# Layer-normed causal cross-attention, then a ternary-weight quantized gated feed-forward block

A Trainium2 kernel in raw Bass, and a series of changes to it. Each change is traced through the code, then its result is given.

The kernel handles 896 tokens as seven tiles of 128 and runs attention as eight units of two batches each. All five engines have their own instruction stream, and the work is laid out in slots: PE transposes and multiplies, ACT and DVE read PSUM, Pool computes layer-norm factors, widened keys and rounding. Miscellaneous PE results go through four PSUM banks in the order of `misc_no`: `misc_written` counts finished writes, and `misc_read[n % NB]` counts finished reads of each bank; `read_misc` picks that semaphore by its local `n` when its last copy is issued. `take_bank` holds PE until the previous job of that bank has been read, and `wait_read` lets any engine wait for a given job. Constants are built by Pool and counted in `const_ready`, while `link` makes Pool wait for its own previous instruction.

## The inputs

The reference program's inputs, by name, type and shape:

~~~text
x: float32 [16, 56, 256]
ctx_512: float32 [16, 1500, 64]
L0_xattn_Wq: float32 [256, 256]
L0_xattn_Wkv_expand: float32 [512, 64]
L0_xattn_Wout: float32 [256, 256]
L0_ffn_w_gate: float32 [1024, 256]
L0_ffn_w_up: float32 [1024, 256]
L0_ffn_w_down: float32 [256, 1024]
~~~

## The kernel

This version passes the check below. Parts that the changes do not touch are left out, as marked.

~~~python
from contextlib import ExitStack
from concourse import mybir
F32, BF16, F16 = mybir.dt.float32, mybir.dt.bfloat16, mybir.dt.float16
ALU = mybir.AluOpType
ACT = mybir.ActivationFunctionType
AX_X = mybir.AxisListType.X
P = 128
EPS = 1e-5
NEG = -3.0e38
MAGIC = 1.5 * 2.0 ** 23
CODED = MAGIC + 0x4600
NT_SLOT0 = 8
GU0 = NT_SLOT0
HT0 = GU0 + 2
DN0 = HT0 + 1
OP_SLOTS = [3, 4, 5, 6, 7, 8, 9]
AMAX_SLOTS = [4, 5, 6, 7, 8, 10, 11]
XQ_SLOTS = [5, 6, 7, 8, 10, 12, 13]
LN1_SLOTS = {-1: [1, 2], 0: [3], 1: [4], 2: [5], 3: [6]}
ABS_SLOTS = {(1, 'vector'): [0], (2, 'scalar'): [1], (3, 'scalar'): [2]}
MEAN_SLOTS = [2, 3, 4]
ROUND_SLOTS = [3, 3, 4, 4, 5, 5]
SIGN_SLOTS = [4, 4, 5, 5, 6, 6]
WARM_PRODUCTS = 9
WARM_MORE = {('wkvT', 1): 3, ('ctxT', 0): 1}
X_PARTS = [(0, 1), (1, 3), (3, 7)]
SYNC_LOADS = ['x0', 'ctx0', 'ctx1', 'x1', 'x2', 'f0', 'wo0', 'f1', 'f2']
ACT_LOADS = ['wkv0', 'ctx2', 'ctx3', 'wq0', 'tables']
K_FIRST, K_REST, K_ALL = (0, 1), (1, 4), (0, 4)
MISC_JOBS = {-1: [('wkvT', 0), ('wkvT', 1), ('ctxT', 0), ('wqT', 0), ('k', 0, K_FIRST, (0, 1)), ('xT', 0), ('q', 0, 1), ('ctxT', 1)],
             0: [('xT', 1), ('k', 0, K_REST, (0,)), ('k', 1, K_ALL, (0,)), ('k', 0, K_REST, (1,)), ('k', 1, K_ALL, (1,)),
                 ('q', 1, 2), ('v', 0), ('v', 2)],
             1: [('xT', 2), ('xT', 3), ('q', 2, 4)],
             2: [('v', 1), ('v', 3)],
             3: [('woT', 0), ('xT', 4), ('xT', 5), ('q', 4, 6)],
             4: [('xT', 6)],
             5: [('q', 6, 8)]}
VECTOR_READS = [('wkvT', 1), ('ctxT', 0), ('k', 0, K_FIRST, (0, 1)), ('k', 0, K_REST, (1,)), ('k', 1, K_ALL, (1,))]
SUB_BEHIND = {0: 2, 1: 2}
WIDE = [('k', 0, K_FIRST, (0, 1)), ('k', 0, K_REST, (0,)), ('k', 0, K_REST, (1,))]
KEY_GROUPS = [[], [(0, 2), (2, 4)]]
WIDENINGS = {2: [(1, 0, 0), (1, 1, 0)],
             3: [(1, 0, 1), (1, 1, 1)]}
ROUNDER = [('gpsimd', 'gpsimd'), ('gpsimd', 'gpsimd'), ('gpsimd', 'gpsimd'), ('gpsimd', 'gpsimd'), ('gpsimd', 'gpsimd'),
           ('gpsimd', 'gpsimd'), ('vector', 'gpsimd')]
FINISHER = ['gpsimd', 'gpsimd', 'gpsimd', 'gpsimd', 'gpsimd', 'vector', 'vector']
def xattn_ffn(nc, x, ctx_512, wq, wkv, wout, w_gate, w_up, w_down, out):
    B, S, C = x.shape
    L = ctx_512.shape[2]
    I = w_gate.shape[0]
    HD = 16
    R = 3
    NB = 4
    NH = C // HD
    T = B * S
    NT = T // P
    HALVES = C // P
    NP = B // 2
    PJ = NP // 2
    Q = 64
    RH = Q // HD
    HV = HD + 1
    CT = 2 * 2 * S
    KT = PJ * 2 * S
    VB = 4
    NC8 = I // P
    GC = 512
    NG = I // GC
    HC = GC // P
    WN = I * C
    WF = WN // P
    PIECE = 1024
    NPIECE = WF // PIECE
    SCALE = float(HD) ** -0.5
    assert T % P == 0 and S <= Q and HALVES == 2 and NG == 2 and KT <= 512 and NT == 7 and L == Q and NP == GU0
    SLOTS = DN0 + NT
    OP_AT = {s: t for t, s in enumerate(OP_SLOTS)}
    AMAX_AT = {s: t for t, s in enumerate(AMAX_SLOTS)}
# ... lines 79 to 81 left out
    DV = 1
    assert [t for s in sorted(LN1_SLOTS) for t in LN1_SLOTS[s]] == list(range(DV, NT)) and max(LN1_SLOTS) <= OP_SLOTS[0]
    K_JOBS = [job for s in sorted(MISC_JOBS) for job in MISC_JOBS[s] if job[0] == "k"]
    Q_JOBS = [job for s in sorted(MISC_JOBS) for job in MISC_JOBS[s] if job[0] == "q"]
# ... lines 86 to 90 left out
    def ht_halves(t):
        return [("ht", t, 0), ("ht", t, 1)] if t == NT - 1 else [("ht", t, None)]
    misc_no = {job: n for n, job in enumerate(misc[-1])}
    for s in range(SLOTS):
# ... lines 95 to 101 left out
        for job in at_jobs + tr_jobs + misc[s] + op_jobs + pv_jobs + at_last + ht_jobs + dn_jobs:
            misc_no[job] = len(misc_no)
    def reader(job):
        return "vector" if job in VECTOR_READS else "scalar"
    with ExitStack() as ctx:
        def sb(name, shape, dt=F32):
            return ctx.enter_context(nc.sbuf_tensor(name, shape, dt))
        def sem(name):
            return ctx.enter_context(nc.semaphore(name))
# ... lines 111 to 166 left out
        SC = ctx.enter_context(nc.psum_tensor("sc", [P, 4, 512], F32))
        MI = [ctx.enter_context(nc.psum_tensor(f"bank{i}", [P, 512], F32)) for i in range(NB)]
# ... lines 169 to 201 left out
        def rounded(t, c):
            e = ROUNDER[t][c]
            return hint_ready[e, c], sum(ROUNDER[i][c] == e for i in range(t + 1))
        def wait_read(eng, *jobs):
            for bank in range(NB):
                counts = [misc_no[j] // NB + 1 for j in jobs if misc_no[j] % NB == bank]
                if counts:
                    eng.wait_ge(misc_read[bank], max(counts))
        def misc_read_at(job):
            return misc_read[misc_no[job] % NB], misc_no[job] // NB + 1
        def finished(t):
            if FINISHER[t] == "vector":
                return misc_read_at(("dn", t))
            return o_ready, FINISHER[:t + 1].count("gpsimd")
        CONSTS = ["ident", "minus_half", "head_mask", "sel", "causal", "ident_h"]
        def const(eng, name):
            eng.wait_ge(const_ready, CONSTS.index(name) + 1)
        def x_part(t):
            return next(i for i, (a, b) in enumerate(X_PARTS) if a <= t < b)
        def widen(eng, ops, c, hf, g):
            j0, j1 = KEY_GROUPS[c][g]
            cols = slice(2 * S * j0, 2 * S * j1)
            n = 2 * S * (j1 - j0)
            const(eng, "head_mask")
            wait_read(eng, *[job for job in K_JOBS if job[1] == c and job[2][0] <= j0 < job[2][1] and hf in job[3]])
            ops.tensor_tensor(k_wide[:, c, hf, :, cols], kT[:, c, hf, None, cols].to_broadcast([P, RH, n]),
                              head_mask[:, 0:RH, None].to_broadcast([P, RH, n]),
                              ALU.mult).then_inc(kw_ready[c][g], 1)
        x_v = x.rearrange("b s c -> (b s) c").rearrange("(t p) c -> p t c", p=P)
        out_v = out.rearrange("b s c -> (b s) c").rearrange("(t p) c -> p t c", p=P)
        def round_h(eng, ops, engine, t, c):
            if ROUNDER[t][c] != engine:
                return
            eng.wait_ge(r_ready, t + 1)
            if t >= 2:
                eng.wait_ge(misc_written, misc_no[("ht", t - 2, None)] + 1)
            ops.tensor_scalar(h_int[:, t % 2, c, :], h_sb[:, t % 3, GC * c:GC * c + GC], r_tok[:, 1, t:t + 1], CODED,
                              ALU.mult, ALU.add).then_inc(hint_ready[engine, c], 1)
        block = ctx.enter_context(nc.Block())
        def load(eng, name):
            kind, i = (name[:-1], int(name[-1])) if name[-1].isdigit() else (name, 0)
            if kind == "x":
                a, b = X_PARTS[i]
                eng.dma_start(x_sb[:, a:b, :], x_v[:, a:b, :]).then_inc(x_in[i], 16)
            elif kind == "ctx":
                eng.dma_start(ctx_sb[S // 2 * i:S // 2 * i + S // 2, :, :],
                              ctx_512[i::4, 0:S, :].rearrange("b (k e) l -> k b (e l)", e=2)).then_inc(ctx_in, 16)
            elif kind == "wkv":
                eng.dma_start(wkv_sb[:, :, :], wkv.rearrange("(p o) c -> p o c", o=4)).then_inc(wkv_in, 16)
            elif kind == "wq":
                eng.dma_start(wq_sb[:, :, :], wq.rearrange("(o p) c -> p o c", p=P)).then_inc(wq_in, 16)
            elif kind == "wo":
                eng.dma_start(wo_sb[:, :, :], wout.rearrange("(o p) c -> p o c", p=P)).then_inc(wo_in, 16)
            else:
                w = (w_gate, w_up, w_down)[i]
                eng.dma_start(wf_sb[:, i, :].rearrange("p (a c) -> p a c", c=w.shape[1]),
                              w.rearrange("(a p) c -> p a c", p=P)).then_inc(wf_in[i], 16)
        def read_misc(eng, copy, job):
            n = misc_no[job]
            kind, i = job[0], job[1]
            bank = MI[n % NB]
            eng.wait_ge(misc_written, n + 1)
            if kind == "wkvT":
                last = copy(wkvT[:, :].rearrange("l (p o) -> l o p", o=4)[:, 2 * i:2 * i + 2, :],
                            bank[:, 0:2 * P].rearrange("l (o p) -> l o p", o=2))
            elif kind == "ctxT":
                last = copy(ctxT[:, KT // 2 * i:KT // 2 * i + KT // 2].rearrange("l (k e) -> l e k", e=2),
                            bank[:, 0:KT // 2].rearrange("l (e k) -> l e k", e=2))
            elif kind == "k" and job in WIDE and reader(job) == "scalar":
                const(eng, "head_mask")
                (j0, j1), (hf,) = job[2:]
                for h in range(RH):
                    last = nc.scalar.activation(k_wide[:, i, hf, h, 2 * S * j0:2 * S * j1], bank[:, 0:2 * S * (j1 - j0)],
                                                ACT.Copy, scale=head_mask[:, h:h + 1])
            elif kind == "k" and job in WIDE:
                const(eng, "head_mask")
                (j0, j1), hfs = job[2:]
                width = 2 * S * (j1 - j0)
                for hf in job[3]:
                    last = nc.vector.tensor_tensor(k_wide[:, i, hf, :, 2 * S * j0:2 * S * j1],
                                                   bank[:, None, width * (hf - hfs[0]):width * (hf - hfs[0]) + width].to_broadcast([P, RH, width]),
                                                   head_mask[:, 0:RH, None].to_broadcast([P, RH, width]), ALU.mult)
            elif kind == "k":
                (j0, j1), hfs = job[2:]
                width = 2 * S * (j1 - j0)
                last = copy(kT[:, i, hfs[0]:hfs[-1] + 1, 2 * S * j0:2 * S * j1],
                            bank[:, 0:len(hfs) * width].rearrange("p (i k) -> p i k", i=len(hfs)))
            elif kind in ("wqT", "woT"):
                last = copy((wqT if kind == "wqT" else woT)[:, :, :],
                            bank[:, :].rearrange("p (i o) -> p i o", i=HALVES))
            elif kind == "xT":
                last = copy(xnT[:, :, P * i:P * i + P], bank[:, 0:C].rearrange("p (i o) -> p i o", i=HALVES))
            elif kind == "q":
                p0, p1 = job[1:]
                last = copy(qT[:, :, 2 * p0:2 * p1, 0:S],
                            bank[:, 0:2 * CT * (p1 - p0) // 2].rearrange("p (i b q) -> p i b q", i=HALVES, q=S), scale=SCALE)
            elif kind == "v":
                eng.wait_ge(pads_ready, 1)
                for par in range(2):
                    last = copy(v_wide[:, VB * i:VB * i + VB, :, HV * par:HV * par + HD],
                                bank[:, :].rearrange("p (b h d) -> p b h d", b=VB, d=HD),
                                scale=parity_mask[:, par:par + 1])
            elif kind == "mean":
                last = copy(w_scale[:, i:i + 1], bank[:, 0:1], bias=EPS)
            elif kind == "tr":
                if i >= 2:
                    eng.wait_ge(misc_written, misc_no[("pv", i - 2)] + 1)
                n0 = 4 * 2 * S * job[2]
                last = nc.scalar.activation(pT[:, i % 2, n0:n0 + 4 * 2 * S].rearrange("p (m b q) -> p m b q", m=4, b=2),
# ... lines 311 to 317 left out
            elif kind == "ht":
                if i >= 2:
                    eng.wait_ge(misc_written, misc_no[("dn", i - 2)] + 1)
                c0, c1 = (0, NC8) if job[2] is None else (HC * job[2], HC * job[2] + HC)
                codes = bank[:, :].bitcast(F16)[:, 0:P * (c1 - c0)]
# ... lines 323 to 338 left out
        def _(pool):
            def done(ins):
                ins.then_inc(const_ready, 1)
            def diagonal(ap, base, cols):
                return nc.gpsimd.affine_select(out=ap, in_=ap, compare_op=ALU.not_equal, fill=1.0, base=base,
                                               pattern=[[-1, cols]], channel_multiplier=1)
            own = sem("pool_chain")
            n = [0]
            def link(ins):
                n[0] += 1
                ins.then_inc(own, 1)
                pool.wait_ge(own, n[0])
            link(nc.gpsimd.memset(ident[:, :], 0.0))
            done(diagonal(ident[:, :], 0, P))
            done(nc.gpsimd.memset(minus_half[:, :], -0.5))
            link(nc.gpsimd.memset(head_mask[:, :], 1.0))
            link(nc.gpsimd.affine_select(out=head_mask[:, :], in_=head_mask[:, :], compare_op=ALU.is_ge, fill=0.0,
                                         base=0, pattern=[[-HD, 2 * RH]], channel_multiplier=1))
            link(nc.gpsimd.affine_select(out=head_mask[:, :], in_=head_mask[:, :], compare_op=ALU.is_ge, fill=0.0,
                                         base=HD - 1, pattern=[[HD, 2 * RH]], channel_multiplier=-1))
            done(nc.gpsimd.tensor_tensor(head_mask[:, 0:RH], head_mask[:, 0:RH], head_mask[:, RH:2 * RH], ALU.add))
            link(nc.gpsimd.memset(sel[:, :], 0.0))
            link(diagonal(sel[:, :], 0, Q))
            done(diagonal(sel[:, :], -Q, Q))
            link(nc.gpsimd.memset(causal[:, :], 0.0))
            link(nc.gpsimd.affine_select(out=causal[0:Q, :], in_=causal[0:Q, :], compare_op=ALU.is_ge, fill=NEG,
                                         base=0, pattern=[[-1, S]], channel_multiplier=1))
            done(nc.gpsimd.affine_select(out=causal[Q:, :], in_=causal[Q:, :], compare_op=ALU.is_ge, fill=NEG,
                                         base=0, pattern=[[-1, S]], channel_multiplier=1))
            const(pool, "causal")
            link(nc.gpsimd.memset(ident_h[:, :], 0.0))
            done(diagonal(ident_h[:, :], 0, P))
            def moments_to_factors(i):
                pool.wait_ge(mv_ready, i + 1)
                nc.gpsimd.tensor_scalar(veps[:, i:i + 1], mv[:, i:i + 1, 1], 1.0, EPS,
                                        ALU.mult, ALU.add).then_inc(veps_ready, 1)
                nc.gpsimd.tensor_scalar(negm[:, i:i + 1], mv[:, i:i + 1, 0], -1.0, 1.0,
                                        ALU.mult, ALU.mult).then_inc(negm_ready, 1)
            def power(i):
                pool.wait_ge(veps_ready, i + 1 - DV)
                nc.gpsimd.tensor_tensor(rstd[:, i:i + 1], veps[:, i:i + 1], minus_half[:, 0:1],
                                        ALU.pow).then_inc(rstd_ready, 1)
            def normalise(i, t, dst, ready):
                pool.wait_ge(negm_ready, i + 1 - DV)
                pool.wait_ge(rstd_ready, i + 1 - DV)
                nc.gpsimd.tensor_scalar(dst, x_sb[:, t, :], negm[:, i:i + 1], rstd[:, i:i + 1],
                                        ALU.add, ALU.mult).then_inc(ready, 1)
            def first_layer_norm(s):
                for t in LN1_SLOTS.get(s, []):
                    moments_to_factors(t)
                    power(t)
                    if t >= 4:
                        pool.wait_ge(misc_written, misc_no[("xT", t - 4)] + 1)
                    normalise(t, t, xn_sb[:, t % 4, :], xn_ready)
            for t in range(DV):
                pool.wait_ge(veps_first, t + 1)
                nc.gpsimd.tensor_tensor(rstd[:, t:t + 1], veps[:, t:t + 1], minus_half[:, 0:1],
                                        ALU.pow).then_inc(rstd_first, 1)
            first_layer_norm(-1)
            def widen_k(s):
                for c, hf, g in WIDENINGS.get(s, []):
                    widen(pool, nc.gpsimd, c, hf, g)
            def second_variance(s):
                if s in OP_AT:
                    moments_to_factors(NT + OP_AT[s])
            def second_rstd(s):
                if s in OP_AT:
                    power(NT + OP_AT[s])
            def second_layer_norm(s):
                if s in OP_AT:
                    t = OP_AT[s]
                    if t >= 2:
                        pool.wait_ge(y_amax_ready, t - 1)
                        pool.wait_ge(yint_ready, t - 1)
                    normalise(NT + t, t, y_sb[:, t % 2, :], yn_ready)
            def round_tokens(s):
                if s in AMAX_AT:
                    t = AMAX_AT[s]
                    pool.wait_ge(y_ready, t + 1)
                    if t >= 2:
                        pool.wait_ge(misc_written, misc_no[("xqT", t - 2)] + 1)
                    nc.gpsimd.tensor_scalar(y_int[:, t % 2, :], y_sb[:, t % 2, :], r_tok[:, 0, t:t + 1], CODED,
                                            ALU.mult, ALU.add).then_inc(yint_ready, 1)
            def round_weights(s):
                for i in range(3 * NPIECE):
                    if s == ROUND_SLOTS[i]:
                        w, c = divmod(i, NPIECE)
                        pool.wait_ge(w_inv_ready, w + 1)
                        piece = wf_sb[:, w, PIECE * c:PIECE * c + PIECE]
                        nc.gpsimd.tensor_scalar(piece, piece, w_inv[:, w:w + 1], MAGIC, ALU.mult,
                                                ALU.add).then_inc(w_int_ready, 1)
            def round_gated(s, c):
                t = s - GU0
                if 0 <= t < NT:
                    round_h(pool, nc.gpsimd, "gpsimd", t, c)
            def add_residual(s):
                t = s - DN0
                if 0 <= t < NT and FINISHER[t] != "vector":
                    wait_read(pool, ("dn", t))
                    nc.gpsimd.tensor_tensor(o_sb[:, t, :], o_sb[:, t, :], x_sb[:, t, :],
                                            ALU.add).then_inc(o_ready, 1)
# ... lines 440 to 456 left out
        def _(act):
            def load_tables(function):
                nc.scalar.activation(table_out[:, :], table_in[:, :], function)
            for name in ACT_LOADS:
# ... lines 461 to 463 left out
                else:
                    load(act, name)
            def copy(dst, src, scale=1.0, bias=0.0):
                return nc.scalar.activation(dst, src, ACT.Copy, scale=scale, bias=bias)
            for job in misc[-1]:
                if reader(job) == "scalar":
                    read_misc(act, copy, job)
            def read_misc_banks(s, first, last):
                jobs = [job for job in misc[s] if reader(job) == "scalar"]
                for job in jobs[first:last]:
                    read_misc(act, copy, job)
            def read_attention(u):
                if 0 <= u < NP:
                    read_misc(act, copy, ("aT", u))
            def exponentials(s):
                u = s - 1
                if 0 <= u < NP:
                    read_misc(act, copy, ("tr", u, 0))
                    read_misc(act, copy, ("tr", u, 1))
                if u == NP - 1:
                    load_tables(ACT.Silu)
            def sum_magnitudes(s):
                for w in ABS_SLOTS.get((s, "scalar"), []):
                    act.wait_ge(wf_in[w], 16)
                    nc.scalar.activation(tern[:, w, :], wf_sb[:, w, :], ACT.Abs,
                                         accum_out=asum[:, w:w + 1]).then_inc(asum_ready[w], 1)
            def ternary_signs(s):
                for i in range(3 * NPIECE):
                    if s == SIGN_SLOTS[i]:
                        act.wait_ge(w_int_ready, i + 1)
                        w, c = divmod(i, NPIECE)
                        cols = slice(PIECE * c, PIECE * c + PIECE)
                        nc.scalar.activation(tern[:, w, cols], wf_sb[:, w, cols], ACT.Sign,
                                             bias=minus_magic[:, :]).then_inc(tern_ready, 1)
            def silu_gate(s, c):
                t = s - GU0
                if 0 <= t < NT:
                    act.wait_ge(gu_scale_ready, t + 1)
                    j = 4 * t + 2 * c
                    act.wait_ge(gu_written, j + 1)
                    if t >= 2:
                        act.wait_ge(h_ready, NG * (t - 2) + c + 1)
                    nc.scalar.activation(g_sb[:, t % 2, GC * c:GC * c + GC], SC[:, j % 4, :], ACT.Silu,
                                         scale=s_out[:, 0, t:t + 1]).then_inc(silu_ready, 1)
            def read_gated(s):
                if 0 <= s - HT0 < NT:
                    read_misc(act, copy, ht_halves(s - HT0)[0])
            def scale_down_product(s):
                t = s - DN0
                if 0 <= t < NT and FINISHER[t] != "vector":
                    n = misc_no[("dn", t)]
                    act.wait_ge(misc_written, n + 1)
                    act.wait_ge(dn_scale_ready, t + 1)
                    nc.scalar.activation(o_sb[:, t, :], MI[n % NB][:, 0:C], ACT.Copy,
                                         scale=s_out[:, 2, t:t + 1]).then_inc(misc_read[n % NB], 1)
            for s in range(NT_SLOT0):
                read_attention(s - 2)
# ... lines 521 to 536 left out
        def _(dve):
            def copy(dst, src, scale=None, bias=None):
                if bias is not None:
                    return nc.vector.tensor_scalar(dst, src, 1.0 if scale is None else scale, bias, ALU.mult, ALU.add)
                if scale is not None:
                    return nc.vector.tensor_scalar(dst, src, scale, 1.0, ALU.mult, ALU.mult)
                return nc.vector.tensor_copy(dst, src)
# ... lines 544 to 555 left out
            def ln1_moments(first, last):
                for t in range(first, last):
                    dve.wait_ge(x_in[x_part(t)], 16)
                    nc.vector.bn_stats(stats[:, t, :], x_sb[:, t, :]).then_inc(stats_ready, 1)
                for t in range(first, last):
                    dve.wait_ge(stats_ready, t + 1)
                    nc.vector.bn_aggr(mv[:, t, :], stats[:, t, :]).then_inc(mv_ready, 1)
            def scores_of(u):
                b = 2 * (u % 2)
                return SC[:, b:b + 2, 0:2 * CT].rearrange("p r (h k) -> p r h k", k=S)
            for t in range(DV):
                ln1_moments(t, t + 1)
                dve.wait_ge(mv_ready, t + 1)
                nc.vector.tensor_scalar(veps[:, t:t + 1], mv[:, t, 1:2], 1.0, EPS,
                                        ALU.mult, ALU.add).then_inc(veps_first, 1)
            for t in range(DV):
                dve.wait_ge(rstd_first, t + 1)
                nc.vector.tensor_scalar(xn_sb[:, t, :], x_sb[:, t, :], mv[:, t, 0:1], rstd[:, t:t + 1],
                                        ALU.subtract, ALU.mult).then_inc(xn_first, 1)
            for job in misc[-1]:
                if reader(job) == "vector":
# ... lines 577 to 580 left out
            def read_misc_banks(s, first, last):
                jobs = [job for job in misc[s] if reader(job) == "vector"]
                for job in jobs[first:last]:
                    read_misc(dve, copy, job)
            def sum_magnitudes(s):
                for w in ABS_SLOTS.get((s, "vector"), []):
                    dve.wait_ge(wf_in[w], 16)
                    nc.vector.tensor_reduce(asum[:, w:w + 1], wf_sb[:, w, :], axis=AX_X, op=ALU.add,
                                            apply_absolute_value=True).then_inc(asum_ready[w], 1)
            def score_maxima(s):
                u = s
                if u < NP:
                    dve.wait_ge(scores_written, u + 1)
                    nc.vector.tensor_reduce(mx[:, u % R, :].rearrange("p (r h) -> p r h", r=2), scores_of(u), axis=AX_X,
                                            op=ALU.max).then_inc(max_ready, 1)
# ... lines 596 to 606 left out
            def divide_by_sums(u):
                if 0 <= u < NP:
                    n = misc_no[("pv", u)]
                    sums = MI[n % NB][:, 0:NH * HV].rearrange("p (h d) -> p h d", h=NH)
                    dve.wait_ge(misc_written, n + 1)
                    nc.vector.reciprocal(rden[:, u % 2, :, None], sums[:, :, HD:HV]).then_inc(rden_ready, 1)
                    dve.wait_ge(rden_ready, u + 1)
                    if u >= 2:
                        dve.wait_ge(misc_written, misc_no[("aT", u - 2)] + 1)
                    nc.vector.tensor_tensor(attn[:, u % 2, :].rearrange("p (h d) -> p h d", h=NH), sums[:, :, 0:HD],
                                            rden[:, u % 2, :, None].to_broadcast([P, NH, HD]),
                                            ALU.mult).then_inc(misc_read[n % NB], 1)
            def first_moments(s):
                for t in LN1_SLOTS.get(s, []):
                    ln1_moments(t, t + 1)
            def add_attention(s):
                if s in OP_AT:
                    t = OP_AT[s]
                    n = misc_no[("op", t)]
                    dve.wait_ge(misc_written, n + 1)
                    nc.vector.tensor_tensor(x_sb[:, t, :], MI[n % NB][:, 0:C], x_sb[:, t, :],
                                            ALU.add).then_inc(misc_read[n % NB], 1)
            def second_stats(s):
                if s in OP_AT:
                    t = OP_AT[s]
                    wait_read(dve, ("op", t))
                    nc.vector.bn_stats(stats[:, NT + t, :], x_sb[:, t, :]).then_inc(stats_ready, 1)
            def second_moments(s):
                if s in OP_AT:
                    t = OP_AT[s]
                    dve.wait_ge(stats_ready, NT + t + 1)
                    nc.vector.bn_aggr(mv[:, NT + t, :], stats[:, NT + t, :]).then_inc(mv_ready, 1)
            def token_maxima(s):
                if s in AMAX_AT:
                    t = AMAX_AT[s]
                    dve.wait_ge(yn_ready, t + 1)
                    nc.vector.tensor_reduce(amax[:, 0, t:t + 1], y_sb[:, t % 2, :], axis=AX_X, op=ALU.max,
                                            apply_absolute_value=True).then_inc(y_amax_ready, 1)
            def token_scales(s):
                if s in AMAX_AT:
                    t = AMAX_AT[s]
                    dve.wait_ge(y_amax_ready, t + 1)
                    nc.vector.tensor_scalar(s_tok[:, 0, t:t + 1], amax[:, 0, t:t + 1], 1.0 / 127.0, EPS,
                                            ALU.mult, ALU.add).then_inc(y_scale_ready, 1)
            def invert_token_scales(s):
                if s in AMAX_AT:
                    t = AMAX_AT[s]
                    dve.wait_ge(y_scale_ready, t + 1)
                    nc.vector.reciprocal(r_tok[:, 0, t:t + 1], s_tok[:, 0, t:t + 1]).then_inc(y_ready, 1)
            def gate_up_scales(s):
                if s in AMAX_AT:
                    t = AMAX_AT[s]
                    dve.wait_ge(y_scale_ready, t + 1)
                    wait_read(dve, ("mean", 0), ("mean", 1))
                    nc.vector.tensor_tensor(s_out[:, 0:2, t], w_scale[:, 0:2], s_tok[:, 0, t:t + 1].to_broadcast([P, 2]),
                                            ALU.mult).then_inc(gu_scale_ready, 1)
            def invert_weight_scale(s):
                for w in range(3):
                    if s == MEAN_SLOTS[w]:
                        wait_read(dve, ("mean", w))
                        nc.vector.reciprocal(w_inv[:, w:w + 1], w_scale[:, w:w + 1]).then_inc(w_inv_ready, 1)
            def gate_times_up(s, c):
                t = s - GU0
                if 0 <= t < NT:
                    j = 4 * t + 2 * c + 1
                    cols = slice(GC * c, GC * c + GC)
                    dve.wait_ge(gu_written, j + 1)
                    dve.wait_ge(silu_ready, NG * t + c + 1)
                    if t >= 3:
                        dve.wait_ge(*rounded(t - 3, c))
                    nc.vector.scalar_tensor_tensor(h_sb[:, t % 3, cols], SC[:, j % 4, :], s_out[:, 1, t:t + 1],
                                                   g_sb[:, t % 2, cols], ALU.mult, ALU.mult).then_inc(h_ready, 1)
            def gated_maxima(s):
                t = s - GU0
                if 0 <= t < NT:
                    dve.wait_ge(h_ready, NG * (t + 1))
                    nc.vector.tensor_reduce(amax[:, 1, t:t + 1], h_sb[:, t % 3, :], axis=AX_X, op=ALU.max,
                                            apply_absolute_value=True).then_inc(h_amax_ready, 1)
            def gated_scales(s):
                t = s - GU0
                if 0 <= t < NT:
                    dve.wait_ge(h_amax_ready, t + 1)
                    nc.vector.tensor_scalar(s_tok[:, 1, t:t + 1], amax[:, 1, t:t + 1], 1.0 / 127.0, EPS,
                                            ALU.mult, ALU.add).then_inc(h_scale_ready, 1)
            def invert_gated_scales(s):
                t = s - GU0
                if 0 <= t < NT:
                    dve.wait_ge(h_scale_ready, t + 1)
                    nc.vector.reciprocal(r_tok[:, 1, t:t + 1], s_tok[:, 1, t:t + 1]).then_inc(r_ready, 1)
                    wait_read(dve, ("mean", 2))
                    nc.vector.tensor_tensor(s_out[:, 2, t:t + 1], s_tok[:, 1, t:t + 1], w_scale[:, 2:3],
                                            ALU.mult).then_inc(dn_scale_ready, 1)
            def round_gated(s, c):
                t = s - GU0
                if 0 <= t < NT:
                    round_h(dve, nc.vector, "vector", t, c)
            def read_last_gated(s):
                if s - HT0 == NT - 1:
                    read_misc(dve, copy, ("ht", NT - 1, 1))
            def add_down_product(s):
                t = s - DN0
                if 0 <= t < NT:
                    if FINISHER[t] != "vector":
                        return
                    n = misc_no[("dn", t)]
                    dve.wait_ge(misc_written, n + 1)
                    dve.wait_ge(dn_scale_ready, t + 1)
                    nc.vector.scalar_tensor_tensor(o_sb[:, t, :], MI[n % NB][:, 0:C], s_out[:, 2, t:t + 1],
                                                   x_sb[:, t, :], ALU.mult, ALU.add).then_inc(misc_read[n % NB], 1)
            for s in range(NT_SLOT0):
                divide_by_sums(s - 2)
# ... lines 718 to 754 left out
        def _(pe):
            def mm(*a, **k):
                return nc.tensor.matmul(*a, **k)
            def take_bank(job):
                n = misc_no[job]
                if n >= NB:
                    pe.wait_ge(misc_read[n % NB], n // NB)
                return MI[n % NB]
            def write_values(i):
                jobs = [("v", i), ("v", i + 2)]
                assert misc_no[jobs[1]] == misc_no[jobs[0]] + 1
                wait_read(pe, ("wkvT", 0), ("wkvT", 1), ("ctxT", 0), ("ctxT", 1))
                pe.wait_ge(pads_ready, 1)
                both = [take_bank(job) for job in jobs]
                wv = wkvT[:, C:2 * C].rearrange("l (h e d) -> l e h d", e=2, d=HD)
                for b in range(VB):
                    c0 = S * (VB * i + b)
                    for half in range(2):
                        rows = slice(Q * half, Q * half + Q)
                        for par in range(2):
                            last = mm(both[half][Q * par:Q * par + Q, P * b:P * b + P], ctxT[rows, c0:c0 + Q],
                                      wv[rows, par, :, :], start=True, stop=True)
                            if b == VB - 1 and par == 1:
                                last.then_inc(misc_written, 1)
            def write_misc(job):
                kind, i = job[0], job[1]
                if kind == "v":
                    if i < 2:
                        write_values(i)
                    return
                bank = take_bank(job)
                if kind == "wkvT":
                    const(pe, "ident")
                    pe.wait_ge(wkv_in, 16)
                    for o in range(2):
                        for c in range(2):
                            last = mm(bank[Q * c:Q * c + Q, P * o:P * o + P], wkv_sb[:, 2 * i + o, :], ident[:, :],
                                      start=True, stop=True)
                elif kind == "ctxT":
                    pe.wait_ge(ctx_in, 64)
                    for e in range(2):
                        for c in range(2):
                            last = mm(bank[Q * c:Q * c + Q, 2 * S * e:2 * S * e + 2 * S],
                                      ctx_sb[:, 2 * c + i, L * e:L * e + L], ident[0:2 * S, 0:2 * S], start=True, stop=True)
                elif kind == "k":
                    rows = slice(Q * i, Q * i + Q)
                    (j0, j1), hfs = job[2:]
                    n = 2 * S * (j1 - j0)
                    wait_read(pe, ("wkvT", 0), ("wkvT", 1), ("ctxT", 0), *[("ctxT", 1)] * (j1 > 2))
                    for k, hf in enumerate(hfs):
                        last = mm(bank[:, n * k:n * k + n], wkvT[rows, P * hf:P * hf + P],
                                  ctxT[rows, 2 * S * j0:2 * S * j1], start=True, stop=True)
                elif kind in ("wqT", "woT"):
                    pe.wait_ge(wq_in if kind == "wqT" else wo_in, 16)
                    w = wq_sb if kind == "wqT" else wo_sb
                    for a in range(HALVES):
                        for o in range(HALVES):
                            last = nc.tensor.transpose(bank[:, C * a + P * o:C * a + P * o + P],
                                                       w[:, o, P * a:P * a + P], ident[:, :])
                elif kind == "xT":
                    if i < DV:
                        pe.wait_ge(xn_first, i + 1)
                    else:
                        pe.wait_ge(xn_ready, i + 1 - DV)
                    for a in range(HALVES):
                        last = nc.tensor.transpose(bank[:, P * a:P * a + P], xn_sb[:, i % 4, P * a:P * a + P],
                                                   ident[:, :])
                elif kind == "q":
                    p0, p1 = job[1:]
                    n = 2 * S * (p1 - p0)
                    t = (2 * S * p1 - 1) // P
                    wait_read(pe, ("wqT", 0), *[("xT", n) for n in range(t + 1)])
                    for o in range(HALVES):
                        for a in range(HALVES):
# ... lines 829 to 834 left out
                elif kind == "xqT":
                    pe.wait_ge(yint_ready, i + 1)
                    const(pe, "ident_h")
                    codes = y_int[:, i % 2, :].bitcast(F16)
                    for a in range(HALVES):
                        last = nc.tensor.transpose(bank[:, :].bitcast(F16)[:, P * a:P * a + P],
                                                   codes[:, 2 * P * a:2 * P * a + 2 * P:2], ident_h[:, :])
                last.then_inc(misc_written, 1)
            def scores(s):
                u = s
                if u >= NP:
                    return
                c, j = divmod(u, PJ)
                b = 2 * (u % 2)
                if u >= 2:
                    pe.wait_ge(sub_ready, u - 1)
                if u == 0:
                    const(pe, "causal")
                    pe.wait_ge(pads_ready, 1)
                wait_read(pe, *[job for job in Q_JOBS if job[1] == u])
                wait_read(pe, *[job for job in WIDE if job[1] == c and job[2][0] <= j < job[2][1]])
                for g, (j0, _) in enumerate(KEY_GROUPS[c]):
                    if j0 == j:
                        pe.wait_ge(kw_ready[c][g], sum(cg == (c, g) for ws in WIDENINGS.values() for cg in [(w[0], w[2]) for w in ws]))
                for r in range(2):
                    rows = slice(Q * r, Q * r + Q)
                    for par in range(2):
                        out_ = SC[Q * par:Q * par + Q, b + r, 0:2 * CT].rearrange("p (h k) -> p h k", k=S)
                        mm(out_, sel[rows, :], causal[rows, None, :].to_broadcast([Q, 2 * RH, S]), start=True, stop=False)
                for hf in range(HALVES):
                    for r in range(2):
                        rows = slice(Q * r, Q * r + Q)
                        for par in range(2):
                            c0 = S * (2 * j + par)
                            out_ = SC[Q * par:Q * par + Q, b + r, CT * hf:CT * hf + CT]
                            last = mm(out_.rearrange("p (h k) -> p h k", k=S), qT[rows, hf, 2 * u + par, :],
                                      k_wide[rows, c, hf, :, c0:c0 + S], start=False, stop=(hf == HALVES - 1))
                last.then_inc(scores_written, 1)
            def transpose_scores(s):
# ... lines 874 to 897 left out
            def transpose_attention(u):
                if 0 <= u < NP:
                    bank = take_bank(("aT", u))
                    wait_read(pe, ("pv", u))
                    for a in range(HALVES):
                        last = nc.tensor.transpose(bank[:, P * a:P * a + P], attn[:, u % 2, P * a:P * a + P], ident[:, :])
                    last.then_inc(misc_written, 1)
# ... lines 905 to 921 left out
            def warm_up(n):
                for _ in range(n):
                    mm(SC[:, 3, :], warm[:, 0:P], warm[:, :], start=True, stop=True)
# ... lines 925 to 929 left out
            def misc_products(s):
                for job in misc[s]:
                    write_misc(job)
            def output_projection(s):
                if s in OP_AT:
                    t = OP_AT[s]
                    need = (P * (t + 1) - 1) // (2 * S)
                    bank = take_bank(("op", t))
                    wait_read(pe, ("woT", 0), *[("aT", u) for u in range(need + 1)])
                    for a in range(HALVES):
                        last = mm(bank[:, 0:C], attnT[:, a, P * t:P * t + P], woT[:, a, :],
                                  start=(a == 0), stop=(a == HALVES - 1))
                    last.then_inc(misc_written, 1)
# ... lines 943 to 989 left out
_INS = ["x", "ctx_512", "L0_xattn_Wq", "L0_xattn_Wkv_expand", "L0_xattn_Wout",
        "L0_ffn_w_gate", "L0_ffn_w_up", "L0_ffn_w_down"]
_OUTS = [((16, 56, 256), "float32")]
def kernel(**inputs):
# ... lines 994 to 999 left out
    for name in _INS:
        a = _np.ascontiguousarray(inputs[name])
        arrays[f"in_{name}_dram"] = a
        args.append(nc.dram_tensor(f"in_{name}_dram", a.shape, _mybir.dt.from_np(a.dtype), kind="ExternalInput").ap())
    for i, (shape, dtype) in enumerate(_OUTS):
        dt = _mybir.dt.from_np(_np.dtype(dtype))
        args.append(nc.dram_tensor(f"out_{i}_dram", shape, dt, kind="ExternalOutput").ap())
# ... lines 1007 to 1010 left out
~~~

## The check

Each version is built for the chip and then run in the instruction-level simulator with its race detector on. The run must end, and the outputs must be finite and agree with the reference within bounds. A version can fail by a data race (a PSUM bank conflict among them), a semaphore race, a deadlock, NaN or inf, wrong values, a read of memory that it has not written, or a refusal by the build. The simulator fills memory that was never written with NaN and refuses most reads of bytes that still belong to an earlier tile.

## Change 1, to the kernel above

~~~diff
--- before.py
+++ after.py
@@ -240,6 +240,9 @@
         block = ctx.enter_context(nc.Block())
         def load(eng, name):
             kind, i = (name[:-1], int(name[-1])) if name[-1].isdigit() else (name, 0)
+            if kind == "hold":
+                eng.wait_ge(wkv_in, 16)
+                return
             if kind == "x":
                 a, b = X_PARTS[i]
                 eng.dma_start(x_sb[:, a:b, :], x_v[:, a:b, :]).then_inc(x_in[i], 16)
@@ -262,8 +265,7 @@
             bank = MI[n % NB]
             eng.wait_ge(misc_written, n + 1)
             if kind == "wkvT":
-                last = copy(wkvT[:, :].rearrange("l (p o) -> l o p", o=4)[:, 2 * i:2 * i + 2, :],
-                            bank[:, 0:2 * P].rearrange("l (o p) -> l o p", o=2))
+                last = copy(wkvT[:, C * i:C * i + C], bank[:, 0:C])
             elif kind == "ctxT":
                 last = copy(ctxT[:, KT // 2 * i:KT // 2 * i + KT // 2].rearrange("l (k e) -> l e k", e=2),
                             bank[:, 0:KT // 2].rearrange("l (e k) -> l e k", e=2))
@@ -366,8 +368,6 @@
             done(nc.gpsimd.affine_select(out=causal[Q:, :], in_=causal[Q:, :], compare_op=ALU.is_ge, fill=NEG,
                                          base=0, pattern=[[-1, S]], channel_multiplier=1))
             const(pool, "causal")
-            link(nc.gpsimd.memset(ident_h[:, :], 0.0))
-            done(diagonal(ident_h[:, :], 0, P))
             def moments_to_factors(i):
                 pool.wait_ge(mv_ready, i + 1)
                 nc.gpsimd.tensor_scalar(veps[:, i:i + 1], mv[:, i:i + 1, 1], 1.0, EPS,
@@ -394,6 +394,8 @@
                 pool.wait_ge(veps_first, t + 1)
                 nc.gpsimd.tensor_tensor(rstd[:, t:t + 1], veps[:, t:t + 1], minus_half[:, 0:1],
                                         ALU.pow).then_inc(rstd_first, 1)
+            link(nc.gpsimd.memset(ident_h[:, :], 0.0))
+            done(diagonal(ident_h[:, :], 0, P))
             first_layer_norm(-1)
             def widen_k(s):
                 for c, hf, g in WIDENINGS.get(s, []):
@@ -786,9 +788,9 @@
                 if kind == "wkvT":
                     const(pe, "ident")
                     pe.wait_ge(wkv_in, 16)
-                    for o in range(2):
+                    for o in range(4):
                         for c in range(2):
-                            last = mm(bank[Q * c:Q * c + Q, P * o:P * o + P], wkv_sb[:, 2 * i + o, :], ident[:, :],
+                            last = mm(bank[Q * c:Q * c + Q, o:C:4], wkv_sb[:, o, :], ident[:, Q * i:Q * i + Q],
                                       start=True, stop=True)
                 elif kind == "ctxT":
                     pe.wait_ge(ctx_in, 64)
@@ -800,7 +802,7 @@
                     rows = slice(Q * i, Q * i + Q)
                     (j0, j1), hfs = job[2:]
                     n = 2 * S * (j1 - j0)
-                    wait_read(pe, ("wkvT", 0), ("wkvT", 1), ("ctxT", 0), *[("ctxT", 1)] * (j1 > 2))
+                    wait_read(pe, ("wkvT", 0), ("ctxT", 0), *[("ctxT", 1)] * (j1 > 2))
                     for k, hf in enumerate(hfs):
                         last = mm(bank[:, n * k:n * k + n], wkvT[rows, P * hf:P * hf + P],
                                   ctxT[rows, 2 * S * j0:2 * S * j1], start=True, stop=True)
~~~

The change makes each `wkvT` job produce one contiguous half of the columns through strided PSUM writes, drops the `("wkvT", 1)` wait from the `k` products, moves the `ident_h` build, and adds a "hold" kind to `load`. Two things are to be checked: whether the `k` products read only `wkvT` columns written by `("wkvT", 0)`, and whether the `o:C:4` products place every weight row in its `wkvT` column.

A `k` product reads `wkvT[rows, P * hf:P * hf + P]` with `hf` 0 or 1, columns 0 to 255. The reader of `("wkvT", i)` now writes `wkvT[:, C * i:C * i + C]`; with `C` = 256, job 0 fills exactly those columns. The remaining wait asks for `misc_read[0]` >= 1, the read of job 0. The V columns are read by `write_values`, which still waits for both jobs.

Weight row r = 4p + o lies in `wkv_sb[p, o, :]`. `ident[:, Q * i:Q * i + Q]` selects p from 64i to 64i + 63, and `o:C:4` places it at bank column o + 4(p - 64i) = r - 256i, which the copy moves to column r. Four `o` times 64 columns on two partition halves fill `bank[:, 0:C]`. Every product has `start=True`; by the Trainium skill's page "PSUM — Partial Sum Buffer" this clears written-bits and leaves data, so all eight pieces survive.

`ident_h` is still the sixth `done`, as `const(pe, "ident_h")` expects, and no load list contains "hold".

Verdict: it passes the check.

Result: the version passed the check.

## Change 2, on top of change 1

~~~diff
--- before.py
+++ after.py
@@ -21,10 +21,10 @@
 MEAN_SLOTS = [2, 3, 4]
 ROUND_SLOTS = [3, 3, 4, 4, 5, 5]
 SIGN_SLOTS = [4, 4, 5, 5, 6, 6]
-WARM_PRODUCTS = 9
+WARM_PRODUCTS = 6
 WARM_MORE = {('wkvT', 1): 3, ('ctxT', 0): 1}
 X_PARTS = [(0, 1), (1, 3), (3, 7)]
-SYNC_LOADS = ['x0', 'ctx0', 'ctx1', 'x1', 'x2', 'f0', 'wo0', 'f1', 'f2']
+SYNC_LOADS = ['x0', 'ctx0', 'ctx1', 'hold', 'x1', 'x2', 'f0', 'wo0', 'f1', 'f2']
 ACT_LOADS = ['wkv0', 'ctx2', 'ctx3', 'wq0', 'tables']
 K_FIRST, K_REST, K_ALL = (0, 1), (1, 4), (0, 4)
 MISC_JOBS = {-1: [('wkvT', 0), ('wkvT', 1), ('ctxT', 0), ('wqT', 0), ('k', 0, K_FIRST, (0, 1)), ('xT', 0), ('q', 0, 1), ('ctxT', 1)],
@@ -802,7 +802,7 @@
                     rows = slice(Q * i, Q * i + Q)
                     (j0, j1), hfs = job[2:]
                     n = 2 * S * (j1 - j0)
-                    wait_read(pe, ("wkvT", 0), ("ctxT", 0), *[("ctxT", 1)] * (j1 > 2))
+                    wait_read(pe, ("wkvT", 0), ("wkvT", 1), ("ctxT", 0), *[("ctxT", 1)] * (j1 > 2))
                     for k, hf in enumerate(hfs):
                         last = mm(bank[:, n * k:n * k + n], wkvT[rows, P * hf:P * hf + P],
                                   ctxT[rows, 2 * S * j0:2 * S * j1], start=True, stop=True)
@@ -854,10 +854,11 @@
                     const(pe, "causal")
                     pe.wait_ge(pads_ready, 1)
                 wait_read(pe, *[job for job in Q_JOBS if job[1] == u])
-                wait_read(pe, *[job for job in WIDE if job[1] == c and job[2][0] <= j < job[2][1]])
+                if u == 0:
+                    wait_read(pe, ("k", 0, K_FIRST, (0, 1)))
                 for g, (j0, _) in enumerate(KEY_GROUPS[c]):
                     if j0 == j:
-                        pe.wait_ge(kw_ready[c][g], sum(cg == (c, g) for ws in WIDENINGS.values() for cg in [(w[0], w[2]) for w in ws]))
+                        pe.wait_ge(kw_ready[c][g], HALVES)
                 for r in range(2):
                     rows = slice(Q * r, Q * r + Q)
                     for par in range(2):
~~~

The change shortens the warm-up, puts a wait on `wkv_in` before the later sync loads, restores the `("wkvT", 1)` wait, and replaces the `WIDE` wait in `scores` by one on `K_FIRST` for unit 0. Two things are to be checked: whether PE is ordered behind the `K_REST` writes of `k_wide` before `scores` reads them, and whether `wkv_in` reaches 16 independently of the held loads.

`("k", 0, K_REST, (0,))` is job 9 in bank 1 and `("k", 0, K_REST, (1,))` is job 11 in bank 3. Their readers write `k_wide` columns 112 to 447, the ones units 1 to 3 use. Later in slot 0 PE writes `("q", 1, 2)`, job 13, and the `v` pair, jobs 14 and 15. `take_bank` for 13 waits for `misc_read[1]` >= 3, met by jobs 1, 5 and 9; for 15 it waits for `misc_read[3]` >= 3, met by jobs 3, 7 and 11. These waits stand in PE's own stream, and `scores(1)` belongs to slot 1, so both reads are finished before it. Unit 0 uses columns 0 to 111, covered by `misc_read[0]` >= 2 for job 4. `HALVES` is 2, which equals the widenings per group of c = 1.

`wkv0` heads `ACT_LOADS`, and its DMA adds 16 to `wkv_in`. The sync list reaches `hold` after `x0`, `ctx0` and `ctx1`; what stands behind it, `x1` onwards, feeds neither `wkv_sb` nor that DMA. The wait therefore ends by itself.

Verdict: it passes the check.

Result: the version passed the check.

## Change 3, to the kernel above

~~~diff
--- before.py
+++ after.py
@@ -27,15 +27,8 @@
 SYNC_LOADS = ['x0', 'ctx0', 'ctx1', 'x1', 'x2', 'f0', 'wo0', 'f1', 'f2']
 ACT_LOADS = ['wkv0', 'ctx2', 'ctx3', 'wq0', 'tables']
 K_FIRST, K_REST, K_ALL = (0, 1), (1, 4), (0, 4)
-MISC_JOBS = {-1: [('wkvT', 0), ('wkvT', 1), ('ctxT', 0), ('wqT', 0), ('k', 0, K_FIRST, (0, 1)), ('xT', 0), ('q', 0, 1), ('ctxT', 1)],
-             0: [('xT', 1), ('k', 0, K_REST, (0,)), ('k', 1, K_ALL, (0,)), ('k', 0, K_REST, (1,)), ('k', 1, K_ALL, (1,)),
-                 ('q', 1, 2), ('v', 0), ('v', 2)],
-             1: [('xT', 2), ('xT', 3), ('q', 2, 4)],
-             2: [('v', 1), ('v', 3)],
-             3: [('woT', 0), ('xT', 4), ('xT', 5), ('q', 4, 6)],
-             4: [('xT', 6)],
-             5: [('q', 6, 8)]}
-VECTOR_READS = [('wkvT', 1), ('ctxT', 0), ('k', 0, K_FIRST, (0, 1)), ('k', 0, K_REST, (1,)), ('k', 1, K_ALL, (1,))]
+MISC_JOBS = {-1: [("wkvT", 0), ("wkvT", 1), ("ctxT", 0), ("wqT", 0), ("k", 0, K_FIRST, (0, 1)), ("xT", 0), ("q", 0, 1), ("ctxT", 1)], 0: [("k", 0, K_REST, (0,)), ("k", 1, K_ALL, (0,)), ("xT", 1), ("k", 0, K_REST, (1,)), ("k", 1, K_ALL, (1,)), ("q", 1, 2), ("v", 0), ("v", 2)], 1: [("xT", 2), ("xT", 3), ("q", 2, 4)], 2: [("v", 1), ("v", 3)], 3: [("woT", 0), ("xT", 4), ("xT", 5), ("q", 4, 6)], 4: [("xT", 6)], 5: [("q", 6, 8)]}
+VECTOR_READS = [('wkvT', 1), ('ctxT', 0), ('k', 0, K_FIRST, (0, 1)),('k', 0, K_REST, (0,))]
 SUB_BEHIND = {0: 2, 1: 2}
 WIDE = [('k', 0, K_FIRST, (0, 1)), ('k', 0, K_REST, (0,)), ('k', 0, K_REST, (1,))]
 KEY_GROUPS = [[], [(0, 2), (2, 4)]]
@@ -276,11 +269,11 @@
             elif kind == "k" and job in WIDE:
                 const(eng, "head_mask")
                 (j0, j1), hfs = job[2:]
-                width = 2 * S * (j1 - j0)
+                n = 2 * S * (j1 - j0)
                 for hf in job[3]:
                     last = nc.vector.tensor_tensor(k_wide[:, i, hf, :, 2 * S * j0:2 * S * j1],
-                                                   bank[:, None, width * (hf - hfs[0]):width * (hf - hfs[0]) + width].to_broadcast([P, RH, width]),
-                                                   head_mask[:, 0:RH, None].to_broadcast([P, RH, width]), ALU.mult)
+                                                   bank[:, None, n * (hf - hfs[0]):n * (hf - hfs[0]) + n].to_broadcast([P, RH, n]),
+                                                   head_mask[:, 0:RH, None].to_broadcast([P, RH, n]), ALU.mult)
             elif kind == "k":
                 (j0, j1), hfs = job[2:]
                 width = 2 * S * (j1 - j0)
@@ -852,10 +845,11 @@
                     const(pe, "causal")
                     pe.wait_ge(pads_ready, 1)
                 wait_read(pe, *[job for job in Q_JOBS if job[1] == u])
-                wait_read(pe, *[job for job in WIDE if job[1] == c and job[2][0] <= j < job[2][1]])
+                if u == 0:
+                    wait_read(pe, ("k", 0, K_FIRST, (0, 1)))
                 for g, (j0, _) in enumerate(KEY_GROUPS[c]):
                     if j0 == j:
-                        pe.wait_ge(kw_ready[c][g], sum(cg == (c, g) for ws in WIDENINGS.values() for cg in [(w[0], w[2]) for w in ws]))
+                        pe.wait_ge(kw_ready[c][g], HALVES)
                 for r in range(2):
                     rows = slice(Q * r, Q * r + Q)
                     for par in range(2):
~~~

The change reorders the slot 0 jobs, alters which `k` jobs the vector engine reads, renames `width` to `n` in one `read_misc` branch, and narrows the `WIDE` wait in `scores`. Two things are to be checked: whether PE is ordered behind the `K_REST` writes of `k_wide` before `scores` reads them, and whether `n` after that branch still selects the job's own `misc_read` bank.

In the new order `("k", 0, K_REST, (0,))` is job 8 in bank 0 and `("k", 0, K_REST, (1,))` is job 11 in bank 3. Later in slot 0, `take_bank` for job 12 waits for `misc_read[0]` >= 3, which jobs 0, 4 and 8 supply. For job 15, taken inside `write_values(0)`, it waits for `misc_read[3]` >= 3, from jobs 3, 7 and 11. Both waits are in PE's stream in slot 0, ahead of `scores(1)`, so columns 112 to 447 are written before units 1 to 3 read them. Unit 0 waits for job 4 itself, and `HALVES` = 2 equals the widenings per group of c = 1.

The branch overwrites `n` after `misc_written` and `bank` have used the job number. Two jobs take it. `K_FIRST` gives n = 112, and 112 % 4 = 0; it is job 4, bank 0. `K_REST` with `(0,)` gives n = 336, and 336 % 4 = 0; it is job 8, bank 0. The `(1,)` job is now ACT's and takes the scalar branch, which leaves `n` = 11. Every increment goes to the right bank.

Verdict: it passes the check.

Result: the version passed the check.

## Change 4, on top of change 3

~~~diff
--- before.py
+++ after.py
@@ -27,7 +27,7 @@
 SYNC_LOADS = ['x0', 'ctx0', 'ctx1', 'x1', 'x2', 'f0', 'wo0', 'f1', 'f2']
 ACT_LOADS = ['wkv0', 'ctx2', 'ctx3', 'wq0', 'tables']
 K_FIRST, K_REST, K_ALL = (0, 1), (1, 4), (0, 4)
-MISC_JOBS = {-1: [("wkvT", 0), ("wkvT", 1), ("ctxT", 0), ("wqT", 0), ("k", 0, K_FIRST, (0, 1)), ("xT", 0), ("q", 0, 1), ("ctxT", 1)], 0: [("k", 0, K_REST, (0,)), ("k", 1, K_ALL, (0,)), ("xT", 1), ("k", 0, K_REST, (1,)), ("k", 1, K_ALL, (1,)), ("q", 1, 2), ("v", 0), ("v", 2)], 1: [("xT", 2), ("xT", 3), ("q", 2, 4)], 2: [("v", 1), ("v", 3)], 3: [("woT", 0), ("xT", 4), ("xT", 5), ("q", 4, 6)], 4: [("xT", 6)], 5: [("q", 6, 8)]}
+MISC_JOBS = {-1: [("wkvT", 0), ("wkvT", 1), ("ctxT", 0), ("wqT", 0), ("k", 0, K_FIRST, (0, 1)), ("xT", 0), ("q", 0, 1), ("ctxT", 1)], 0: [("xT", 1), ("k", 0, K_REST, (0,)), ("k", 1, K_ALL, (0,)), ("k", 0, K_REST, (1,)), ("k", 1, K_ALL, (1,)), ("q", 1, 2), ("v", 0), ("v", 2)], 1: [("xT", 2), ("xT", 3), ("q", 2, 4)], 2: [("v", 1), ("v", 3)], 3: [("woT", 0), ("xT", 4), ("xT", 5), ("q", 4, 6)], 4: [("xT", 6)], 5: [("q", 6, 8)]}
 VECTOR_READS = [('wkvT', 1), ('ctxT', 0), ('k', 0, K_FIRST, (0, 1)),('k', 0, K_REST, (0,))]
 SUB_BEHIND = {0: 2, 1: 2}
 WIDE = [('k', 0, K_FIRST, (0, 1)), ('k', 0, K_REST, (0,)), ('k', 0, K_REST, (1,))]
@@ -845,11 +845,10 @@
                     const(pe, "causal")
                     pe.wait_ge(pads_ready, 1)
                 wait_read(pe, *[job for job in Q_JOBS if job[1] == u])
-                if u == 0:
-                    wait_read(pe, ("k", 0, K_FIRST, (0, 1)))
+                wait_read(pe, *[job for job in WIDE if job[1] == c and job[2][0] <= j < job[2][1]])
                 for g, (j0, _) in enumerate(KEY_GROUPS[c]):
                     if j0 == j:
-                        pe.wait_ge(kw_ready[c][g], HALVES)
+                        pe.wait_ge(kw_ready[c][g], sum(cg == (c, g) for ws in WIDENINGS.values() for cg in [(w[0], w[2]) for w in ws]))
                 for r in range(2):
                     rows = slice(Q * r, Q * r + Q)
                     for par in range(2):
~~~

The change moves `("xT", 1)` to the front of slot 0 and restores the `WIDE` wait and the computed `kw_ready` count in `scores`. Two things are to be checked: whether `n` in `read_misc`, after the vector `WIDE` branch, selects the `misc_read` semaphore of the bank each renumbered job occupies, and whether the waits in `scores` cover every `k_wide` column it reads.

`read_misc` sets `n = misc_no[job]`, and the vector `WIDE` branch overwrites it with `2 * S * (j1 - j0)`: 112 for `K_FIRST`, 336 for `K_REST`, both 0 modulo 4. `K_FIRST` is job 4 in bank 0, which fits. With `("xT", 1)` in front as job 8, `("k", 0, K_REST, (0,))` is job 9 in bank 1, read by DVE, yet its read is credited to `misc_read[0]`.

For job 12 in bank 0, `take_bank` waits for `misc_read[0]` >= 3: jobs 0 and 4 give 2, and ACT's read of job 8 is meant as the third. DVE's stray increment waits for `misc_written` >= 10 and is unordered with that read, so PE can overwrite bank 0 under ACT. PE meets this before job 13, whose `misc_read[1]` >= 3 would stay at 2 and block.

In `scores` the waits name jobs 4, 9 and 11, columns 0 to 447, and 2 widenings per group of c = 1. That list is complete, but job 9's wait rests on the count that the branch withholds.

Verdict: it fails with a semaphore race.

Result: the version failed with a semaphore race.

~~~text
SemaphoreRace: DVE (I-623) increments semaphore 132:misc_read0 from 3 to 4 and is not ordered after PE (I-1053)'s wait for it >= 3, which can be met by Activation (I-347) (incremented it to 3) and also by this update: on hardware the wait may pass after either.
~~~

## Change 5, on top of change 3

This one passes the check and is taken as given; later changes start from it.

~~~diff
--- before.py
+++ after.py
@@ -845,11 +845,10 @@
                     const(pe, "causal")
                     pe.wait_ge(pads_ready, 1)
                 wait_read(pe, *[job for job in Q_JOBS if job[1] == u])
-                if u == 0:
-                    wait_read(pe, ("k", 0, K_FIRST, (0, 1)))
+                wait_read(pe, *[job for job in WIDE if job[1] == c and job[2][0] <= j < job[2][1]])
                 for g, (j0, _) in enumerate(KEY_GROUPS[c]):
                     if j0 == j:
-                        pe.wait_ge(kw_ready[c][g], HALVES)
+                        pe.wait_ge(kw_ready[c][g], sum(cg == (c, g) for ws in WIDENINGS.values() for cg in [(w[0], w[2]) for w in ws]))
                 for r in range(2):
                     rows = slice(Q * r, Q * r + Q)
                     for par in range(2):
~~~

## Change 6, on top of change 5

~~~diff
--- before.py
+++ after.py
@@ -28,7 +28,7 @@
 ACT_LOADS = ['wkv0', 'ctx2', 'ctx3', 'wq0', 'tables']
 K_FIRST, K_REST, K_ALL = (0, 1), (1, 4), (0, 4)
 MISC_JOBS = {-1: [("wkvT", 0), ("wkvT", 1), ("ctxT", 0), ("wqT", 0), ("k", 0, K_FIRST, (0, 1)), ("xT", 0), ("q", 0, 1), ("ctxT", 1)], 0: [("k", 0, K_REST, (0,)), ("k", 1, K_ALL, (0,)), ("xT", 1), ("k", 0, K_REST, (1,)), ("k", 1, K_ALL, (1,)), ("q", 1, 2), ("v", 0), ("v", 2)], 1: [("xT", 2), ("xT", 3), ("q", 2, 4)], 2: [("v", 1), ("v", 3)], 3: [("woT", 0), ("xT", 4), ("xT", 5), ("q", 4, 6)], 4: [("xT", 6)], 5: [("q", 6, 8)]}
-VECTOR_READS = [('wkvT', 1), ('ctxT', 0), ('k', 0, K_FIRST, (0, 1)),('k', 0, K_REST, (0,))]
+VECTOR_READS = [('wkvT', 1), ('ctxT', 0), ('k', 0, K_FIRST, (0, 1)),('k', 0, K_REST, (1,))]
 SUB_BEHIND = {0: 2, 1: 2}
 WIDE = [('k', 0, K_FIRST, (0, 1)), ('k', 0, K_REST, (0,)), ('k', 0, K_REST, (1,))]
 KEY_GROUPS = [[], [(0, 2), (2, 4)]]
~~~

The change moves the read of `('k', 0, K_REST, (0,))` from the vector engine to the scalar engine and that of `('k', 0, K_REST, (1,))` the other way. Two things are to be checked: whether `n` in `read_misc`, after the vector `WIDE` branch, selects the `misc_read` semaphore of the job's bank, and whether each engine's slot 0 reads still cover all its jobs.

`("k", 0, K_REST, (1,))` is job 11, in bank 3. As a vector read it takes the branch that sets `n = 2 * S * (j1 - j0)`, here 336, and 336 % 4 = 0. DVE's read of bank 3 is therefore credited to `misc_read[0]`. `("k", 0, K_REST, (0,))`, job 8 in bank 0, is now read by ACT in the scalar branch, where `n` stays 8.

Before job 12 enters bank 0, `take_bank` waits for `misc_read[0]` >= 3. Jobs 0 and 4 give 2, and ACT's read of job 8 is the intended third. DVE's increment waits for `misc_written` >= 12 and not for ACT's read of job 8, so either engine can supply the third; if DVE does, PE overwrites bank 0 while ACT still reads it. Job 15 waits for `misc_read[3]` >= 3, which stays at 2 from jobs 3 and 7 and would block PE, but job 12 comes first.

The slot 0 split is complete: ACT has jobs 8, 9, 10 and 12 to 15, DVE has 11. The reads are all there; one of them signals the wrong bank.

Verdict: it fails with a semaphore race.

Result: the version failed with a semaphore race.

~~~text
SemaphoreRace: PE (I-1053) waits for semaphore $132 misc_read0 >= 3, which can be met by Activation (I-351) (incremented it to 3) and also by DVE (I-623) (incremented it to 4): on hardware the wait may pass after either.
~~~
